# A change to a kernel

A Trainium2 kernel in raw Bass. Each change is traced through the code before it is run; then its result is given, and at the end why.

## The inputs

From the reference program:

~~~python
kernel_name = 'mk_adaln_ffn_d2_seqx_r8_8e9ffb'
~~~

The reference program's inputs, by name, type and shape:

~~~text
x: float32 [128, 32, 128]
cond_8: float32 [128, 8]
L0_cond_W_base: float32 [128, 128]
L0_cond_b_base: float32 [128]
L0_cond_As: float32 [8, 16, 128]
L0_cond_Bs: float32 [8, 128, 16]
L0_ffn_kernel: bfloat16 [128, 128]
L0_ffn_input_scale: float32 [1]
L0_ffn_kernel_scale: float32 [1]
L0_ffn_bias: bfloat16 [128]
L1_cond_weight: float32 [8, 128, 128]
L1_cond_mask: float32 [128, 128]
L1_cond_bias: float32 [128]
L1_ffn_ln1_g: float32 [128]
L1_ffn_ln1_b: float32 [128]
L1_ffn_ln2_g: float32 [128]
L1_ffn_ln2_b: float32 [128]
L1_ffn_wq: float32 [128, 128]
L1_ffn_bq: float32 [128]
L1_ffn_wk: float32 [128, 128]
L1_ffn_bk: float32 [128]
L1_ffn_wv: float32 [128, 128]
L1_ffn_bv: float32 [128]
L1_ffn_wo: float32 [128, 128]
L1_ffn_bo: float32 [128]
L1_ffn_gate_w: float32 [128, 8]
L1_ffn_gate_b: float32 [8]
L1_ffn_w1: float32 [8, 128, 512]
L1_ffn_b1: float32 [8, 512]
L1_ffn_w2: float32 [8, 512, 128]
L1_ffn_b2: float32 [8, 128]
~~~

## The kernel

This version passes the check below. Parts that the changes do not touch are left out, as marked.

~~~python
from contextlib import ExitStack
import numpy as np
import concourse.bass as bass
from concourse import mybir
F32 = mybir.dt.float32
BF16 = mybir.dt.bfloat16
U32 = mybir.dt.uint32
ALU = mybir.AluOpType
ACT = mybir.ActivationFunctionType
AX = mybir.AxisListType
P = 128
B, S, H = 128, 32, 128
N_TOK = B * S
G = 8
R = 16
LORA_SCALE = 2.0
NH, D = 16, 8
E, F = 8, 512
EPS = 1e-5
CHUNK = 512
NC = N_TOK // CHUNK
CB = CHUNK // S
NG = CHUNK // P
GB = P // S
HQ = 4
NI = H // 32
FB = F // P
ROW = 2 * H + 1
REGION = N_TOK + P
NT = (N_TOK + E * (P - 1)) // P
SNAP = 6
NT1 = SNAP * (CHUNK // P) - (E - 1)
NT2 = NT - NT1
NF1, NF2 = -(-NT1 // 4), -(-NT2 // 4)
NEARLY = 2
PAD_ID = 65536
FP8_MAX_IN = 464.0
F32_MAX = 3.4028234e38
MIX_BANK = (1, 2, 1, 3)
FIRST_STEPS, FIRST_PAIR = 24, 19
SECOND_STEPS, SECOND_PAIR = 20, 15
SETUP_STEPS = 13
W1_WIDTH = F + FB + H
NDMA = 8
# ... lines 45 to 57 stand in the diff
    ctx = ExitStack()
# ... lines 59 to 65 stand in the diff
            wo_mm xp ln2 rstd2 nmr2 hn2 resid tr2 hn2_t gate_mm pick rank_mm ids ids_cast slot scattered
            sched1 sched2 pads rows_in0 rows_in1 rows_in2 rows_in3 w1_in0 w1_in1 w1_in2 w1_in3 w1_copy t_tr t_xt mid_mm relu_a relu_v out_mm
            tiles_tr1 tiles_tr2 res fin stored0 stored1 stored2 stored3 held_pe held_dve held_pool""".split()
        sem = {n: ctx.enter_context(nc.semaphore(n)) for n in names}
        def wait(eng, name, value):
            if isinstance(value, int) and value <= 0:
                return
            eng.wait_ge(sem[name], value)
        def wait_turn(eng, name, s, u, turns):
            wait(eng, f"{name}{u}", (16 // turns) * (s - u) + 16)
        def hold(eng, name):
            eng.sem_inc(sem[name], 1)
        pk = [sb(f"pack{n}_sb", [P, w]) for n, w in enumerate(WIDTH)]
        col = {}
        for n, part in enumerate(PACK):
            at = 0
            for name, w in part:
                col[name] = pk[n][:, at:at + w]
                at += w
        k8_in = sb("k8_in", [P, H], BF16)
        bias8_in = sb("bias8_in", [P, 1], BF16)
        k8f = sb("k8f", [P, H])
        k8_magic = sb("k8_magic", [P, H])
        k8_guard = sb("k8_guard", [P, H])
        k8 = sb("k8", [P, H], BF16)
        bias8f = sb("bias8f", [P, 1])
        r_in = sb("r_in", [P, 1])
        r_k = sb("r_k", [P, 1])
        s_out = sb("s_out", [P, 1])
        bk_mask = sb("bk_mask", [P, HQ])
        minus_half = sb("minus_half", [P, NG])
        ones_b = sb("ones_b", [P, P], BF16)
        upper_b = sb("upper_b", [P, P], BF16)
        pad = sb("pad", [P, ROW])
# ... lines 100 to 173 left out
        so = ctx.enter_context(nc.psum_tensor("so", [P, 4, 512], F32))
        dn = [ctx.enter_context(nc.psum_tensor(f"d{n}", [P, 512], F32)) for n in range(4)]
# ... lines 176 to 180 left out
        def gates(m):
            return dn[3] if isinstance(m, int) and m >= NC - 2 else dn[0]
        def turned_back(j):
            return dn[3] if isinstance(j, int) and j == NC - 1 else dn[1]
        def heads_out(h):
            return so[:, :, :].rearrange("p b (g h s) -> p (b g) h s", g=NG, h=HQ)[:, :, h, :]
        def setup_dve(dve):
            done = sem["setup"]
# ... lines 189 to 198 left out
        def setup_k8_dve(dve):
            done = sem["setup"]
            dve.wait_ge(sem["in8"], 32)
            dve.tensor_scalar(k8f[:, :], k8_in[:, :], r_k[:, 0:1], None, ALU.mult).then_inc(done, 1)
            dve.wait_ge(done, 7)
            dve.tensor_scalar(k8_magic[:, :].bitcast(U32), k8f[:, :].bitcast(U32), 0x7F800000, None,
                              ALU.bitwise_and).then_inc(done, 1)
            dve.tensor_scalar(k8_guard[:, :], k8f[:, :], F32_MAX / FP8_MAX_IN, 0.0, ALU.mult,
                              ALU.mult).then_inc(done, 1)
            dve.wait_ge(done, 9)
            dve.tensor_scalar(k8_magic[:, :], k8_magic[:, :], 2.0 ** -6, 1.5 * 2.0 ** 20, ALU.max,
                              ALU.mult).then_inc(done, 1)
            dve.wait_ge(done, 10)
            dve.tensor_tensor(k8_magic[:, :], k8_magic[:, :], k8_guard[:, :], ALU.add).then_inc(done, 1)
            dve.wait_ge(done, 11)
            dve.tensor_tensor(k8f[:, :], k8f[:, :], k8_magic[:, :], ALU.add).then_inc(done, 1)
            dve.wait_ge(done, 12)
            dve.tensor_tensor(k8[:, :], k8f[:, :], k8_magic[:, :], ALU.subtract).then_inc(done, 1)
            dve.wait_ge(done, 13)
        def setup2_dve(dve):
            done = sem["setup2"]
# ... lines 220 to 226 left out
        def split_dve(dve, n, bias, count):
            done = sem["split"]
# ... lines 229 to 239 left out
        def split_mix_dve(dve):
            dve.memset(sel_b[:, :], 0.0).then_inc(sem["sel"], 1)
            dve.wait_ge(sem["sel"], 1)
            for u in range(3):
                dve.memset(sel_b[32 * u:32 * u + 1, :], 1.0).then_inc(sem["sel"], 1)
            split_dve(dve, 0, col["mix_bias"], 0)
        def split_out_dve(dve):
            dve.wait_ge(sem["bias_mm"], 1)
            dve.tensor_tensor(bo2[:, :], so[:, 0, 0:H], col["bo"], ALU.add).then_inc(sem["setup2"], 1)
            dve.wait_ge(sem["setup2"], 5)
# ... lines 250 to 262 left out
        def bank_mid(s, k):
            n = 0 if k < 3 else 2
            return dn[n][:, (k % 3) * P:(k % 3 + 1) * P] if side(s) == 0 else so[:, n, (k % 3) * P:(k % 3 + 1) * P]
        def bank_turn(s):
            return dn[1][:, 0:P] if side(s) == 0 else so[:, 1, 0:P]
        def bank_out(s):
            n = 2 if s < NT1 else 3
            return dn[n][:, P:P + H] if side(s) == 0 else so[:, n, P:P + H]
# ... lines 271 to 277 left out
        def pad_rows(eng, e):
            eng.wait_ge(sem["consts"], 10)
# ... lines 280 to 282 left out
        def moe_sp(sp):
            expert = expert_words(sp)
            def load_rows(s):
                u = s % 4
                table, n = (rows1_u, s) if s < NT1 else (rows2_u, s - NT1)
                row = sp.value_load(table[0:1, n:n + 1], min_val=0, max_val=E * REGION)
                wait(sp, "res", s - 3)
                wait(sp, "t_tr", s - 3)
                wait(sp, f"stored{u}", 4 * (s - u) - 16)
                sp.dma_start(rin[s % 8][:, :], routed[bass.ds(row, P), :]).then_inc(sem[f"rows_in{u}"], 16)
            def load_w1(s):
                u = s % 4
                wait(sp, "res", s - 3)
                wait(sp, "mid_mm", s - 3)
                wait(sp, "relu_a", 3 * (s - 3))
                wait(sp, "relu_v", s - 3)
                sp.dma_start(w1s[u][:, :], w1[bass.ds(expert(s) * P, P), :]).then_inc(sem[f"w1_in{u}"], 16)
            sp.wait_ge(sem["sched1"], FIRST_STEPS)
            sp.wait_ge(sem["scattered"], 16 * NG * SNAP)
            for s in range(NT1):
# ... lines 303 to 305 left out
                if s >= NT1 - E // 2:
                    pad_rows(sp, s - (NT1 - E // 2))
            sp.wait_ge(sem["sched2"], SECOND_STEPS)
            sp.wait_ge(sem["pads"], 16 * (E + 1))
            sp.wait_ge(sem["scattered"], 16 * NG * NC)
            for s in range(NT1, NT):
                load_rows(s)
        def moe_pe(pe):
# ... lines 314 to 322 left out
            def hidden(s):
# ... lines 324 to 332 left out
                for k in range(FB):
# ... lines 334 to 336 left out
                    mm = pe.matmul(bank_mid(s, k), w1s[s % 4][:, k * P:(k + 1) * P], xt[s % 2][:, :], start=True, stop=True)
                mm.then_inc(sem["mid_mm"], 1)
            def output(s):
# ... lines 340 to 346 left out
                for k in range(FB):
                    mm = pe.matmul(bank_out(s), mid[s % 2][:, k, :], col["w2"][:, bass.ds(e * F + k * H, H)],
                                   start=(k == 0), stop=(k == FB - 1))
                mm.then_inc(sem["out_mm"], 1)
# ... lines 351 to 357 left out
        def pairs_pe(pe, bank, name):
            for k in range(2):
                mm = pe.transpose(bank[0:1, k * P:(k + 1) * P], sched["pair"][:, k:k + 1], col["ident"])
            mm.then_inc(sem[name], 1)
# ... lines 362 to 379 left out
        def tables_dve(dve):
# ... lines 381 to 418 left out
            def first_b():
                wait(dve, "tiles_tr1", 1)
                packed(link1, dn[2], rows1_u, eights1_u, t["fours1"], NT1, NF1)
# ... lines 422 to 435 left out
            def second_b():
                wait(dve, "tiles_tr2", 1)
                packed(link2, dn[3], rows2_u, eights2_u, t["fours"], NT2, NF2)
# ... lines 439 to 504 left out
                u = s % 4
                wait_turn(pool, "rows_in", s, u, 4)
                wait(pool, "t_tr", s + 1)
                weights(pool, s)
                wait(pool, "fin", s - 3)
                hold(pool, "held_pool")
                pool.tensor_tensor(res[u][:, :], rin[s % 8][:, H:2 * H], w1s[u][:, F + FB:], ALU.add).then_inc(sem["res"], 1)
            def store(s):
                u = s % 4
                wait(pool, "res", s + 1)
                wait(pool, "fin", s + 1)
                hold(pool, "held_pool")
                pool.indirect_dma_start(out, bass.IndirectOffsetOnAxis(rin[s % 8][:, 2 * H:ROW].bitcast(U32), 0), ob[u][:, :], None,
                                        bounds_check=N_TOK - 1, oob_is_err=False).then_inc(sem[f"stored{u}"], 16)
            def step(s):
                if not ends(s) and not ends(s + 1):
                    residual(s + 2)
                store(s)
            return residual, store, step
        block = ctx.enter_context(nc.Block())
        def run(eng, iteration, between=None):
            iteration(0, None, None, None, 0)
            if between:
                between(eng)
            iteration(1, 0, None, None, 1)
            iteration(2, 1, 0, None, 0)
            loops = (NC - 3) // 2
            with eng.Fori(0, loops) as i:
                for u in range(2):
                    m = 2 * i + u
                    iteration(m + 3, m + 2, m + 1, m, (u + 1) % 2)
            for m in range(2 * loops, NC):
                iteration(*(c if c < NC else None for c in (m + 3, m + 2, m + 1)), m, (m + 1) % 2)
        @block.sync
# ... lines 539 to 551 stand in the diff
            run(sp, iteration)
            sp.wait_ge(sem["consts"], 10)
            sp.dma_start(routed[E * REGION:E * REGION + P, :], pad[:, :]).then_inc(sem["pads"], 16)
            moe_sp(sp)
        @block.tensor
        def _(pe):
            turn, hidden, output, step = moe_pe(pe)
            def late(m):
                return isinstance(m, int) and m >= NC - 2
# ... lines 561 to 567 stand in the diff
                return pe.matmul(bank[:, :], sel_b[0:96, :], b3[0:96, n, :].unsqueeze(1).to_broadcast([96, NG, H]),
                                 start=True, stop=False, skip_group_check=True)
            def scores(j, blocks):
                for g in range(NG):
                    for b in range(GB):
                        for i in blocks:
                            f = slice(32 * i, 32 * i + 32)
                            mm = pe.matmul(so[32 * b:32 * b + 32, i, g * P:(g + 1) * P],
                                           qt[f, (g * GB + b) * S:(g * GB + b + 1) * S],
                                           kx[f, g * GB + b, :, :].rearrange("p h s -> p (h s)"),
                                           start=True, stop=True, tile_position=(32 * i, 32 * b))
                            if (g, b) == (NG - 1, GB - 1):
                                mm.then_inc(sem["s_mm"], 1)
            def values(groups_of):
                for g in groups_of:
                    for b in range(GB):
                        f = slice(32 * b, 32 * b + 32)
                        for i in range(NI):
                            mm = pe.matmul(so[32 * i:32 * i + 32, b, g * P:(g + 1) * P],
                                           v[f, g, 32 * i:32 * i + 32], pt[f, i, g * P:(g + 1) * P],
                                           start=True, stop=True, tile_position=(32 * b, 32 * i))
                return mm
            def coded(a, n):
                wait(pe, "q8", 2 * (a + 1))
                wait(pe, "wb_out", 4 * a + 2)
                if n is not None:
                    wait(pe, "hn_t", n + 1)
                if isinstance(a, int) and a == 0:
                    pe.wait_ge(sem["setup"], SETUP_STEPS)
                pe.matmul(dn[2][:, :], k8[:, :], q8[:, :], start=True, stop=True).then_inc(sem["y_mm"], 1)
            def iteration(a, n, j, m, p):
                q = 1 - p
                if a is not None:
                    wait_turn(pe, "x_in", a, p, 2)
                    wait(pe, "q_out", a - 1)
                    pe.matmul(dn[0][:, :], col["lora_a"], xb[:, p, :], start=True, stop=True).then_inc(sem["h_mm"], 1)
                if m is not None:
                    wait(pe, "rcx", m + 1)
                    wait(pe, "kx_out", HQ * min(m + 2, NC) if isinstance(m, int) else HQ * (m + 2))
                    if isinstance(m, int) and m == NC - 1:
                        wait(pe, "slot", 5 * m)
                    for g in range(NG):
                        mm = pe.transpose(turned_back(m)[:, g * P:(g + 1) * P],
                                          rc[:, g * NH:(g + 1) * NH, :].rearrange("p h d -> p (h d)"), col["ident"])
                    mm.then_inc(sem["rt_mm"], 1)
                if a is not None:
                    wait(pe, "y_out", a)
                    pe.matmul(dn[2][:, :], col["w_base"], xb[:, p, :], start=True, stop=False)
                if m is not None:
                    wait(pe, "v_out", m + 2 if not isinstance(m, int) else min(m + 2, NC))
                    wait(pe, "hn2_t", m)
                    if isinstance(m, int) and m == 0:
                        pe.wait_ge(sem["split"], 6)
                    if isinstance(m, int) and m == NC - 1:
                        wait(pe, "o_t", m + 1)
                    bias(dn[3], 1)
                    wait(pe, "o_t", m + 1)
                    for g in range(NG):
                        mm = pe.matmul(dn[3][:, g * P:(g + 1) * P], o_t[:, g, :, :].rearrange("p b s -> p (b s)"),
                                       col["wo"], start=False, stop=(g == NG - 1), skip_group_check=True)
                    mm.then_inc(sem["wo_mm"], 1)
                if a is not None:
                    wait(pe, "hs", a + 1)
                    pe.matmul(dn[2][:, :], col["lora_b"], hs[:, :], start=False, stop=True).then_inc(sem["u_mm"], 1)
# ... lines 632 to 639 left out
                if n is not None:
                    wait(pe, "hs", a + 1 if a is not None else NC)
                    wait(pe, "q_out", n)
                    if isinstance(n, int) and n == 0:
                        pe.wait_ge(sem["split"], 3)
                        pe.wait_ge(sem["sel"], 4)
                    bias(dn[0], 0)
                    wait(pe, "x1", n + 1)
                    wait(pe, "wb_out", 4 * (n + 1))
                    for g in range(NG):
                        for b in range(GB):
                            c = g * GB + b
                            mm = pe.matmul(dn[0][32 * b:32 * b + 32, g * P:(g + 1) * P],
                                           x1[:, q, c * S:(c + 1) * S], wb[:, c, :], start=False,
                                           stop=(c == CB - 1), skip_group_check=True)
                    mm.then_inc(sem["z_mm"], 1)
                if a is not None:
                    wait(pe, "ybd", a + 1)
                    wait(pe, "wb_out", 4 * a)
                    if m is not None:
                        wait(pe, "o_t", m + 1)
                    elif n is not None:
                        wait(pe, "kx_out", HQ * n)
                    pe.wait_ge(sem["mix_masked"], 1)
                    mix(a, 0)
                if j is not None:
                    wait(pe, "o_t", j)
                    wait(pe, "q_out", j + 1)
                    wait(pe, "kx_out", HQ * (j + 1))
                    if isinstance(j, int) and j == 0:
                        pe.wait_ge(sem["setup2"], 5)
                    hold(pe, "held_pe")
                    scores(j, range(0, 2))
                    scores(j, range(2, NI))
                if a is not None:
                    wait(pe, "u_out", a + 1)
                    mix(a, 1)
                if m is not None:
                    wait(pe, "hn2", NG * (m + 1))
                    wait(pe, "xp", m + 1)
                    for g in range(NG):
                        mm = pe.transpose(dn[3][:, g * P:(g + 1) * P], rows[:, g, 0:H], col["ident"])
# ... lines 682 to 687 stand in the diff
                if late(m) and m == NC - 1:
                    step(4)
                if m is not None:
                    wait(pe, "hn2_t", m + 1)
                    if n is not None:
                        wait(pe, "z", n + 1)
                    else:
                        wait(pe, "slot", 5 * m)
                    for g in range(NG):
                        mm = pe.matmul(gates(m)[:, g * E:(g + 1) * E], hn2_t[:, g * P:(g + 1) * P], col["gate_w"],
                                       start=True, stop=True)
                    mm.then_inc(sem["gate_mm"], 1)
                if a is not None:
                    if m is not None:
                        wait(pe, "hn2_t", m + 1)
                    elif n is not None:
                        wait(pe, "v_out", n)
                    mix(a, 3)
                if late(m) and m == NC - 1:
                    step(5)
                if n is not None:
                    wait(pe, "hn", NG * (n + 1))
                    wait(pe, "wb_out", 4 * a + 2 if a is not None else 4 * NC)
                    wait(pe, "y_out", a if a is not None else NC)
                    for g in range(NG):
                        mm = pe.transpose(dn[2][:, g * P:(g + 1) * P], hn[:, g * P:(g + 1) * P], col["ident"])
                    mm.then_inc(sem["hn_tr"], 1)
                if m is not None:
                    wait(pe, "pick", 6 * (m + 1))
                    pe.matmul(gates(m)[:, 64:64 + NG * E], upper_b[:, :], oh_b[:, :, :].rearrange("p g e -> p (g e)"),
                              start=True, stop=False, skip_group_check=True)
                    for g in range(NG):
                        mm = pe.matmul(gates(m)[:, 64 + (g + 1) * E:64 + (NG + 1) * E].rearrange("p (g e) -> p g e", e=E),
                                       ones_b[:, :], oh_b[:, g, :].unsqueeze(1).to_broadcast([P, NG - g, E]),
                                       start=False, stop=(g == NG - 1), skip_group_check=True)
                    mm.then_inc(sem["rank_mm"], 1)
                if late(m) and m == NC - 2:
# ... lines 725 to 727 left out
                    pairs_pe(pe, dn[2], "tiles_tr1")
                if n is not None:
                    wait(pe, "hn_t", n + 1)
                    wait(pe, "wb_out", 4 * a + 3 if a is not None else 4 * NC)
                    pe.matmul(dn[1][:, :], col["wk"], hn_t[:, :], start=True, stop=True).then_inc(sem["qkv_mm"], 1)
# ... lines 733 to 736 left out
                    for g in range(NG):
                        mm = pe.transpose(dn[3][:, g * P:(g + 1) * P], x1[:, q, g * P:(g + 1) * P], col["ident"])
                    mm.then_inc(sem["x1_tr"], 1)
# ... lines 740 to 748 left out
                if n is not None:
                    if m is not None:
                        wait(pe, "slot", 5 * m + 2)
                    pe.matmul(dn[0][:, :], col["wq"], hn_t[:, :], start=True, stop=True).then_inc(sem["qkv_mm"], 1)
                if a is not None and not (isinstance(a, int) and a == 0):
                    coded(a, n)
                if n is not None:
                    wait(pe, "x1_tok", n + 1)
                    for g in range(NG):
                        mm = pe.matmul(dn[3][:, g * P:(g + 1) * P], hn_t[:, g * P:(g + 1) * P], col["wv"],
                                       start=True, stop=True)
                    mm.then_inc(sem["qkv_mm"], 1)
                if isinstance(a, int) and a == 1:
                    pe.wait_ge(sem["setup2"], 1)
                    pe.matmul(so[:, 0, 0:H], bv_b[:, :], col["wo"], start=True, stop=True).then_inc(sem["bias_mm"], 1)
                if late(m) and m == NC - 2:
                    pe.wait_ge(sem["in3"], 16)
                    output(0)
            pe.wait_ge(sem["in0"], 16)
            run(pe, iteration)
            for s in range(6, 10):
                step(s)
            wait(pe, "sched2", SECOND_PAIR)
            pairs_pe(pe, dn[3], "tiles_tr2")
            for s in range(10, NT1):
                step(s)
            turn(NT1)
            hidden(NT1)
            turn(NT1 + 1)
            for s in range(NT1, NT):
                step(s)
        @block.scalar
        def _(act):
            normed, relu, step = moe_act(act)
            def exponentials(j, blocks):
                for i in blocks:
                    wait(act, "ssub", NI * j + i + 1)
                    act.activation(pr[:, i, :], pr[:, i, :], ACT.Exp, scale=float(D) ** -0.5).then_inc(sem["sexp"], 1)
            def mix_out(a, k):
                wait(act, "wb_mm", 4 * a + k + 1)
                wait(act, "z_mm", a)
                act.activation(wb[:, :, 32 * k:32 * k + 32].rearrange("p b (u o) -> p b u o", u=2),
                               dn[MIX_BANK[k]][:, :].rearrange("p (u o b) -> p b u o", u=2, o=16),
                               ACT.Copy).then_inc(sem["wb_out"], 1)
            def masked(h):
                act.activation(kx[:, :, h, :], dn[1][:, :].rearrange("p (b s) -> p b s", s=S), ACT.Identity,
                               bias=bk_mask[:, h:h + 1], scale=col["mask_h"][:, h:h + 1]).then_inc(sem["kx_out"], 1)
            def coded(a):
                wait(act, "y_mm", a + 1)
                wait(act, "yb2", a)
# ... lines 799 to 804 stand in the diff
            def iteration(a, n, j, m, p):
                q = 1 - p
                last = isinstance(m, int) and m == NC - 1
                if a is not None:
                    wait(act, "u_mm", a + 1)
                    act.activation(ub[:, :], dn[2][:, :], ACT.Identity, bias=col["b_base"]).then_inc(sem["u_out"], 1)
                    wait(act, "u_out", a + 1)
                    wait(act, "pow2", a)
                    wait(act, "guard", a)
                    act.activation(uv[:, :], ub[:, :], ACT.Copy, scale=r_in[:, 0:1]).then_inc(sem["uv"], 1)
                    wait(act, "gv", a)
                    act.activation(uvs[:, :], ub[:, :], ACT.Copy, scale=r_in20[:, 0:1]).then_inc(sem["uvs"], 1)
                    mix_out(a, 0)
                if n is not None:
                    wait(act, "ln1", 2 * NG * n + NG)
                    wait(act, "xp", n - 1)
                    act.activation(z[:, q, :], dn[0][:, :], ACT.Copy).then_inc(sem["z"], 1)
                if last:
                    relu(1)
                    normed(2)
                    relu(2)
                    normed(3)
                    step(2)
                if m is not None:
                    wait(act, "nmr2", m + 1)
                    wait(act, "scattered", 16 * NG * m)
                    for g in range(NG):
                        act.activation(rows[:, g, 0:H], xp[:, g * P:(g + 1) * P], ACT.Identity,
                                       bias=nmr2[:, g:g + 1], scale=rs2[:, 1, g:g + 1]).then_inc(sem["hn2"], 1)
                if j is not None:
                    exponentials(j, range(0, 1))
                if a is not None:
                    mix_out(a, 1)
                if last:
                    step(3)
                if m is not None:
                    wait(act, "tr2", m + 1)
                    wait(act, "gate_mm", m)
                    act.activation(hn2_t[:, :], dn[3][:, :], ACT.Identity, bias=col["ln2_b"],
# ... lines 844 to 857 left out
                if isinstance(a, int) and a == 0:
                    coded(a)
                if n is not None:
                    wait(act, "hn_tr", n + 1)
                    wait(act, "qkv_mm", 3 * n)
                    act.activation(hn_t[:, :], dn[2][:, :], ACT.Identity, bias=col["ln1_b"],
# ... lines 864 to 869 left out
                    exponentials(j, range(3, NI))
                if n is not None:
                    wait(act, "qkv_mm", 3 * n + 1)
                    wait(act, "s_mm", NI * n)
                    for h in range(2):
                        masked(h)
                    wait(act, "x1_tr", n + 1)
                    wait(act, "resid", n - 1)
                    act.activation(x1_tok[:, q, :], dn[3][:, :], ACT.Copy).then_inc(sem["x1_tok"], 1)
                    for h in range(2, HQ):
                        masked(h)
                if j is not None:
                    wait(act, "pv_mm", j + 1)
                    wait(act, "o_t", j)
                    act.activation(acc[:, :, :], heads_out(0), ACT.Copy,
                                   scale=col["mask_h"][:, 0:1]).then_inc(sem["diag0"], 1)
                if n is not None:
                    wait(act, "qkv_mm", 3 * n + 2)
                    act.activation(qt[:, :], dn[0][:, :], ACT.Identity, bias=col["bq"]).then_inc(sem["q_out"], 1)
                if j is not None:
                    wait(act, "recip", j + 1)
                    wait(act, "rt_mm", j)
                    act.activation(rc[:, :, :], r64[:, :].unsqueeze(2).to_broadcast([P, NG * NH, D]),
                                   ACT.Copy).then_inc(sem["rcx"], 1)
                if a is not None and not (isinstance(a, int) and a == 0):
                    coded(a)
                if isinstance(m, int) and m == NC - 2:
                    normed(0)
                    relu(0)
                    normed(1)
                if n is not None:
                    wait(act, "qkv_mm", 3 * n + 3)
                    wait(act, "pv_mm", n)
# ... lines 903 to 910 stand in the diff
                step(s)
                if s >= NT1 - E // 2 - 3 and s < NT1 - 3:
                    pad_rows(act, E // 2 + s - (NT1 - E // 2 - 3))
            normed(NT1)
            normed(NT1 + 1)
            relu(NT1)
            for s in range(NT1, NT):
                step(s)
        @block.vector
        def _(dve):
            setup_dve(dve)
            first_pair, first_b, second_a, second_b = tables_dve(dve)
            relu, finish, step = moe_dve(dve)
            def norm(stats, mean_var, src, signal, count):
                for g in range(NG):
                    dve.bn_stats(stats[:, g, :], src(g)).then_inc(sem[signal], 1)
                wait(dve, signal, 2 * NG * count + NG)
                hold(dve, "held_dve")
                for g in range(NG):
                    dve.bn_aggr(mean_var[:, g, :], stats[:, g, :]).then_inc(sem[signal], 1)
            def pick(m):
                sums, first, order = (gates(m)[:, 128 * u:128 * u + NG * E].rearrange("p (g e) -> p g e", e=E)
                                      for u in (1, 2, 3))
                wait(dve, "gate_mm", m + 1)
                dve.tensor_tensor(sums, gates(m)[:, 0:NG * E].rearrange("p (g e) -> p g e", e=E),
                                  over_groups(col["gate_b"]), ALU.add).then_inc(sem["pick"], 1)
                wait(dve, "pick", 6 * m + 1)
                dve.tensor_reduce(lmax[:, :], sums, AX.X, ALU.max).then_inc(sem["pick"], 1)
                wait(dve, "pick", 6 * m + 2)
                dve.tensor_tensor(first, sums, lmax[:, :].unsqueeze(2).to_broadcast([P, NG, E]),
                                  ALU.is_equal).then_inc(sem["pick"], 1)
                wait(dve, "pick", 6 * m + 3)
                dve.tensor_tensor(order, first, over_groups(col["rank8"]), ALU.mult).then_inc(sem["pick"], 1)
# ... lines 944 to 972 left out
                                  m16.unsqueeze(2).to_broadcast([P, NG * HQ, S]),
                                  ALU.subtract).then_inc(sem["ssub"], 1)
            def other_head(j, h):
                wait(dve, "diag", 3 * j + h - 1)
                dve.scalar_tensor_tensor(acc[:, :, :], heads_out(h), col["mask_h"][:, h:h + 1], acc[:, :, :],
                                         ALU.mult, ALU.add).then_inc(sem["diag"], 1)
            def turned(j, i):
                wait(dve, "sexp", NI * j + i + 1)
                wait(dve, "pv_mm", j)
                dve.transpose(pt[:, i, :], pr[:, i, :]).then_inc(sem["st"], 1)
            def adapted(a):
                wait(dve, "h_mm", a + 1)
                wait(dve, "u_mm", a)
                dve.tensor_tensor(hs[:, :].rearrange("p (b s) -> p b s", s=S),
                                  dn[0][:, :].rearrange("p (b s) -> p b s", s=S),
                                  col["lora_w"][:, bass.ds(a * CB, CB)].unsqueeze(2).to_broadcast([P, CB, S]),
                                  ALU.mult).then_inc(sem["hs"], 1)
            def power(a):
                wait(dve, "uv", a + 1)
                wait(dve, "q8", 2 * a)
                dve.tensor_scalar(magic[:, :].bitcast(U32), uv[:, :].bitcast(U32), 0x7F800000, 0x00400000,
                                  ALU.bitwise_and, ALU.bitwise_or).then_inc(sem["pow2"], 1)
            def eighth(a):
                wait(dve, "pow2", a + 1)
                wait(dve, "gv", a + 1)
                dve.scalar_tensor_tensor(gv[:, :], magic[:, :], 1.5 * 2.0 ** -6, gv[:, :], ALU.max,
                                         ALU.add).then_inc(sem["q8"], 1)
                wait(dve, "q8", 2 * a + 1)
                wait(dve, "y_mm", a)
                dve.scalar_tensor_tensor(q8[:, :], magic[:, :], 1.5 * 2.0 ** -6, gv[:, :], ALU.max,
                                         ALU.subtract).then_inc(sem["q8"], 1)
            def iteration(a, n, j, m, p):
                q = 1 - p
# ... lines 1006 to 1012 stand in the diff
                    wait(dve, "diag", 3 * (m + 1))
                    wait(dve, "rt_mm", m + 1)
                    wait(dve, "wo_mm", m)
                    dve.tensor_tensor(o_t[:, :, :, :].rearrange("p g b s -> p b g s"),
                                      acc[:, :, :].rearrange("p (b g) s -> p b g s", b=GB),
                                      turned_back(m)[:, :].rearrange("p (g b s) -> p b g s", g=NG, b=GB),
                                      ALU.mult).then_inc(sem["o_t"], 1)
                if last:
                    finish(0)
# ... lines 1022 to 1029 stand in the diff
                    wait(dve, "wo_mm", m + 1)
                    wait(dve, "z", m + 1)
                    wait(dve, "resid", m)
                    wait(dve, "hn2", NG * m)
                    dve.tensor_tensor(xp[:, :], dn[3][:, :], z[:, q, :], ALU.add).then_inc(sem["xp"], 1)
                    wait(dve, "xp", m + 1)
                    norm(bn2, mv2, lambda g: xp[:, g * P:(g + 1) * P], "ln2", m)
                if n is not None:
                    wait(dve, "z_mm", n + 1)
                    norm(bn, mv, lambda g: dn[0][:, g * P:(g + 1) * P], "ln1", n)
                if last:
                    relu(1)
                    finish(1)
                    relu(2)
                if m is not None:
                    wait(dve, "rstd2", 2 * (m + 1))
                    dve.scalar_tensor_tensor(nmr2[:, :], mv2[:, :, 0], -1.0, rs2[:, 1, :], ALU.mult,
                                             ALU.mult).then_inc(sem["nmr2"], 1)
                if last:
                    step(2)
# ... lines 1050 to 1055 stand in the diff
                    wait(dve, "rstd1", 2 * (n + 1))
                    dve.scalar_tensor_tensor(nmr[:, :], mv[:, :, 0], -1.0, rs[:, 1, :], ALU.mult,
                                             ALU.mult).then_inc(sem["nmr1"], 1)
                if j is not None:
                    shifted(j, 1)
                    turned(j, 0)
                    shifted(j, 2)
                if last:
                    step(4)
                if m is not None:
                    pick(m)
                if last:
                    step(5)
                if j is not None:
                    shifted(j, 3)
                if early:
                    first_pair()
                if j is not None:
                    turned(j, 1)
                    turned(j, 2)
                if m is not None:
                    rank(m, p)
                if j is not None:
                    turned(j, 3)
                if m is not None:
                    place(m)
                if early:
                    first_b()
                if a is not None:
                    eighth(a)
                if isinstance(a, int) and a == 1:
                    split_out_dve(dve)
                if j is not None:
# ... lines 1089 to 1113 left out
        def _(pool):
            pool.memset(minus_half[:, :], -0.5).then_inc(sem["consts"], 1)
            pool.memset(pad[:, 0:2 * H], 0.0).then_inc(sem["consts"], 1)
            pool.memset(pad[:, 2 * H:ROW].bitcast(U32), PAD_ID).then_inc(sem["consts"], 1)
            pool.memset(ybd[:, :, :], 0.0).then_inc(sem["consts"], 1)
            for n in range(4):
                pool.memset(sched[f"c{n}"][:, :], 0.0).then_inc(sem["consts"], 1)
            pool.memset(sched["fours"][:, :], 0.0).then_inc(sem["consts"], 1)
            pool.memset(sched["fours1"][:, :], 0.0).then_inc(sem["consts"], 1)
            pool.wait_ge(sem["consts"], 10)
# ... lines 1124 to 1130 left out
            def summed(j, half):
                e32 = pr[:, 2 * half:2 * half + 2, :].rearrange("p i (n s) -> p (i n) s", s=S)
                f = slice(32 * half, 32 * half + 32)
                wait(pool, "sexp", NI * j + 2 * half + 2)
                pool.tensor_tensor(t16[:, f, :], e32[:, :, 0:16], e32[:, :, 16:32], ALU.add).then_inc(sem["sums"], 1)
                wait(pool, "sums", 6 * j + 3 * half + 1)
                pool.tensor_tensor(t8[:, f, :], t16[:, f, 0:8], t16[:, f, 8:16], ALU.add).then_inc(sem["sums"], 1)
                wait(pool, "sums", 6 * j + 3 * half + 2)
                wait(pool, "rsum", j)
                pool.tensor_tensor(t4[:, f, :], t8[:, f, 0:4], t8[:, f, 4:8], ALU.add).then_inc(sem["sums"], 1)
            def iteration(a, n, j, m, p):
                q = 1 - p
                if isinstance(a, int) and a == 0:
                    pool.wait_ge(sem["in1"], 16)
                if a is not None:
                    wait(pool, "wb_mm", 4 * a)
                    hold(pool, "held_pool")
                    pool.tensor_tensor(ybd[:, :, :],
                                       col["y_rep"][:, bass.ds(a * CB, CB)].unsqueeze(1).to_broadcast([P, 16, CB]),
                                       col["mask_o"].unsqueeze(2).to_broadcast([P, 16, CB]),
                                       ALU.mult).then_inc(sem["ybd"], 1)
                if m is not None:
                    rstd(rs2, mv2, "rstd2", "ln2", m)
                    if isinstance(m, int) and m == SNAP:
# ... lines 1155 to 1178 left out
                early, last = (isinstance(m, int) and m == k for k in (NC - 2, NC - 1))
# ... lines 1180 to 1204 left out
                    wait(pool, "x1_tr", a - 1)
                    pool.tensor_tensor(x1[:, p, :], xb[:, p, :], yb2[:, :], ALU.add).then_inc(sem["x1"], 1)
            run(pool, iteration)
            store(6)
            for s in range(7, NT1):
                step(s)
            residual(NT1)
            residual(NT1 + 1)
            for s in range(NT1, NT):
                step(s)
            for u in range(4):
                pool.wait_ge(sem[f"stored{u}"], 16 * ((NT - u + 3) // 4))
def shape_constants():
    p = np.arange(P)
    c = {
        "ident": np.eye(P),
        "mask_o": (p[:, None] // G == np.arange(16)),
        "mask_h": (p[:, None] % 32 // D == np.arange(HQ)),
        "upper": (p[:, None] < p[None, :]),
        "ids": p[:, None] + P * np.arange(N_TOK // P),
        "region": np.broadcast_to(REGION * np.arange(E), (P, E)),
        "rank8": np.broadcast_to(E - np.arange(E), (P, E)),
        "tile_no": p[:, None],
        "tile_at": P * p[:, None],
        "octal": np.broadcast_to(8 ** (np.arange(4 * NF2) % 4), (P, 4 * NF2)),
        "expert_no": np.broadcast_to(np.arange(E), (P, E)),
    }
    return {k: np.ascontiguousarray(x, np.float32) for k, x in c.items()}
def kernel(**inputs):
    import concourse.bacc as bacc
    from concourse.bass_utils import run_bass_kernel_spmd
    a = {k: np.asarray(x) for k, x in inputs.items()}
    def rows(x):
# ... lines 1238 to 1243 stand in the diff
    parts = shape_constants() | {
        "lora_a": a["L0_cond_As"].reshape(P, H).T,
        "w_base": a["L0_cond_W_base"].T,
        "lora_b": a["L0_cond_Bs"].transpose(0, 2, 1).reshape(P, H),
        "lora_w": np.repeat(a["cond_8"].T, R, axis=0),
        "b_base": column(a["L0_cond_b_base"]),
# ... lines 1250 to 1257 stand in the diff
        "ln2_g": column(a["L1_ffn_ln2_g"]), "ln2_b": column(a["L1_ffn_ln2_b"]),
        "bq": column(a["L1_ffn_bq"]), "bk": column(a["L1_ffn_bk"]),
        "mix_bias": rows(a["L1_cond_bias"]), "bv": column(a["L1_ffn_bv"]), "bo": rows(a["L1_ffn_bo"]),
        "gate_b": rows(a["L1_ffn_gate_b"]),
# ... lines 1262 to 1268 stand in the diff
    arrays["kernel8"] = np.ascontiguousarray(a["L0_ffn_kernel"])
    arrays["bias8"] = np.ascontiguousarray(a["L0_ffn_bias"].reshape(P, 1))
    nc = bacc.Bacc("TRN2", target_bir_lowering=False, num_devices=1)
    dram = {name: nc.dram_tensor(name, x.shape, mybir.dt.from_np(x.dtype), kind="ExternalInput").ap()
            for name, x in arrays.items()}
    out = nc.dram_tensor("out", (N_TOK, H), F32, kind="ExternalOutput").ap()
    build(nc, dram["x_t"], [dram[f"pack{n}"] for n in range(len(PACK))], dram["w1"], dram["kernel8"], dram["bias8"], out)
    r = run_bass_kernel_spmd(nc, [arrays], core_ids=[0])
    return np.asarray(r.results[0]["out"]).reshape(B, S, H)
~~~

## The check

Each version is built for the chip and then run in the instruction-level simulator with its race detector on. The run must end, and the outputs must be finite and agree with the reference within bounds. A version can fail by a data race, a semaphore race, a deadlock, NaN or inf, wrong values, a read of memory that it has not written, or a refusal by the build. The simulator fills memory that was never written with NaN and refuses most reads of bytes that still belong to an earlier tile. The race detector takes semaphore waits and drains, with what follows from them, as order. Queue order serves between TensorE's matmuls and transposes, except in the row-tile case below; on another engine it does not order a compute instruction's write after an earlier compute instruction's read, whatever the distance. It also counts as data races, when nothing orders them, two engines on one PSUM bank and 32-partition quadrant, reads included; two matmuls from different row tiles of one tiling mode into one bank and quadrant; and two Pool instructions in which different Q7 cores both read or both write the same 16 partitions, the cores being counted from each operand's start partition. A wait on an engine's compute instruction covers its earlier compute instructions. Most reads of SBUF or PSUM bytes last written under another tensor's name are refused, padding included.

## Change 1, to the kernel above

~~~diff
--- before.py
+++ after.py
@@ -45,13 +45,14 @@
 PACK = [
     [("lora_a", H), ("w_base", H), ("lora_b", H), ("lora_w", B), ("b_base", 1), ("s_in", 1), ("s_k", 1),
      ("mix_bias", H)],
-    [("mask_o", 16), ("y_rep", B), ("mix_w", G * H), ("mix_mask", G * H)],
+    [("mask_o", 16), ("y_rep", B), ("mix_w0", G * H // 2), ("mix_mask0", G * H // 2)],
     [("ident", P), ("wq", H), ("wk", H), ("wv", H), ("wo", H), ("gate_w", E), ("ln1_g", 1), ("ln1_b", 1),
      ("ln2_g", 1), ("ln2_b", 1), ("bq", 1), ("bk", 1), ("mask_h", HQ), ("bv", 1), ("bo", H),
      ("gate_b", E), ("upper", P), ("ids", N_TOK // P), ("region", E), ("rank8", E), ("tile_no", 1),
      ("tile_at", 1), ("expert_no", E), ("octal", 4 * NF2)],
     [("w2", E * F)],
     [("w1b", E * W1_WIDTH)],
+    [("mix_w1", G * H // 2), ("mix_mask1", G * H // 2)],
 ]
 WIDTH = [sum(w for _, w in part) for part in PACK]
 def build(nc, x_t, packs, w1, kernel8, bias8, out):
@@ -59,7 +60,7 @@
     with ctx:
         def sb(name, shape, dt=F32):
             return ctx.enter_context(nc.sbuf_tensor(name, shape, dt))
-        names = """in0 in1 in2 in3 in4 in8 consts mix_masked setup setup2 split sel bias8_out bias_mm x_in0 x_in1
+        names = """in0 in1 in2 in3 in4 in5 in8 consts mix_masked setup setup2 split sel bias8_out bias_mm x_in0 x_in1
             h_mm hs u_mm u_out uv uvs pow2 guard gv q8 y_mm y_out yb2 x1 ybd wb_mm wb_out
             pieces z_mm x1_tr x1_tok z ln1 rstd1 nmr1 hn hn_tr hn_t qkv_mm q_out kx_out v_out
             s_mm smax ssub sexp st sums rsum recip rcx pv_mm rt_mm diag0 diag o_t
@@ -539,13 +540,15 @@
         def _(sp):
             sp.dma_start(pk[0][:, :], packs[0]).then_inc(sem["in0"], 16)
             sp.dma_start(xb[:, 0, :], x_t[:, 0:CHUNK]).then_inc(sem["x_in0"], 16)
+            sp.dma_start(pk[1][:, :], packs[1]).then_inc(sem["in1"], 16)
+            sp.dma_start(pk[5][:, :], packs[5]).then_inc(sem["in5"], 16)
             sp.dma_start(k8_in[:, :], kernel8).then_inc(sem["in8"], 16)
             sp.dma_start(bias8_in[:, :], bias8).then_inc(sem["in8"], 16)
             def iteration(a, n, j, m, p):
                 if a is not None and not (isinstance(a, int) and a == 0):
                     wait(sp, "x1", a - 1)
                     sp.dma_start(xb[:, p, :], x_t[:, bass.ds(a * CHUNK, CHUNK)]).then_inc(sem[f"x_in{p}"], 16)
-                if isinstance(a, int) and a < 3:
+                if isinstance(a, int) and 0 < a < 3:
                     sp.dma_start(pk[a + 1][:, :], packs[a + 1]).then_inc(sem[f"in{a + 1}"], 16)
                 if isinstance(a, int) and a == NC - 1:
                     sp.dma_start(pk[4][:, :], packs[4]).then_inc(sem["in4"], 16)
@@ -561,7 +564,7 @@
             def mix(a, k):
                 for u in range(2):
                     blk = 2 * k + u
-                    mm = pe.matmul(dn[MIX_BANK[k]][:, u * 256:(u + 1) * 256], col["mix_w"][:, blk * P:(blk + 1) * P],
+                    mm = pe.matmul(dn[MIX_BANK[k]][:, u * 256:(u + 1) * 256], col[f"mix_w{k // 2}"][:, (blk % 4) * P:(blk % 4 + 1) * P],
                                    ybd[:, :, :].rearrange("p o b -> p (o b)"), start=True, stop=True)
                 mm.then_inc(sem["wb_mm"], 1)
             def bias(bank, n):
@@ -682,6 +685,7 @@
                     mm.then_inc(sem["tr2"], 1)
                 if a is not None:
                     wait(pe, "wb_out", 4 * a + 1)
+                    pe.wait_ge(sem["mix_masked"], 2)
                     mix(a, 2)
                 if isinstance(a, int) and a == 0:
                     coded(a, n)
@@ -799,6 +803,8 @@
                 act.activation(yb[:, :], dn[2][:, :], ACT.Copy, scale=s_out[:, 0:1]).then_inc(sem["y_out"], 1)
                 wait(act, "y_out", a + 1)
                 if isinstance(a, int) and a == 0:
+                    act.wait_ge(sem["in8"], 32)
+                    act.activation(bias8f[:, :], bias8_in[:, :], ACT.Copy).then_inc(sem["bias8_out"], 1)
                     act.wait_ge(sem["bias8_out"], 1)
                 wait(act, "x1", a)
                 act.activation(yb2[:, :], yb[:, :], ACT.Identity, bias=bias8f[:, 0:1]).then_inc(sem["yb2"], 1)
@@ -903,8 +909,6 @@
                     act.activation(v[:, :, :], groups(dn[3][:, :]), ACT.Copy).then_inc(sem["v_out"], 1)
             def between(act):
                 act.wait_ge(sem["setup2"], 4)
-            act.wait_ge(sem["in8"], 32)
-            act.activation(bias8f[:, :], bias8_in[:, :], ACT.Copy).then_inc(sem["bias8_out"], 1)
             act.wait_ge(sem["setup"], 6)
             run(act, iteration, between)
             for s in range(4, NT1):
@@ -1006,7 +1010,6 @@
                 early, last = (isinstance(m, int) and m == k for k in (NC - 2, NC - 1))
                 if isinstance(a, int) and a == 0:
                     split_mix_dve(dve)
-                    setup_k8_dve(dve)
                 if m is not None:
                     other_head(m, 3)
                 if m is not None:
@@ -1022,8 +1025,10 @@
                 if a is not None:
                     adapted(a)
                 if isinstance(a, int) and a == 0:
-                    dve.wait_ge(sem["in1"], 16)
-                    dve.tensor_tensor(col["mix_w"], col["mix_w"], col["mix_mask"], ALU.mult).then_inc(sem["mix_masked"], 1)
+                    for half, landed in enumerate(("in1", "in5")):
+                        dve.wait_ge(sem[landed], 16)
+                        w = col[f"mix_w{half}"]
+                        dve.tensor_tensor(w, w, col[f"mix_mask{half}"], ALU.mult).then_inc(sem["mix_masked"], 1)
                 if isinstance(a, int) and a == 1:
                     setup2_dve(dve)
                 if m is not None:
@@ -1050,6 +1055,8 @@
                     step(3)
                 if a is not None:
                     power(a)
+                if isinstance(a, int) and a == 0:
+                    setup_k8_dve(dve)
                 if j is not None:
                     shifted(j, 0)
                 if n is not None:
@@ -1238,6 +1245,8 @@
         return np.broadcast_to(x.reshape(1, -1), (P, x.size))
     def column(x):
         return x.reshape(P, 1)
+    mix_w = a["L1_cond_weight"].reshape(G, 8, 16, H).transpose(2, 0, 1, 3).reshape(P, G * H)
+    mix_mask = np.repeat(a["L1_cond_mask"].reshape(8, 16, H).transpose(1, 0, 2), G, axis=0).reshape(P, G * H)
     w1 = a["L1_ffn_w1"].transpose(1, 0, 2)
     b1 = a["L1_ffn_b1"].reshape(E, FB, P).transpose(2, 0, 1)
     b2 = np.broadcast_to(a["L1_ffn_b2"], (P, E, H))
@@ -1250,8 +1259,8 @@
         "s_in": rows(a["L0_ffn_input_scale"]),
         "s_k": rows(a["L0_ffn_kernel_scale"]),
         "y_rep": np.tile(a["cond_8"].T, (16, 1)),
-        "mix_w": a["L1_cond_weight"].reshape(G, 8, 16, H).transpose(2, 0, 1, 3).reshape(P, G * H),
-        "mix_mask": np.repeat(a["L1_cond_mask"].reshape(8, 16, H).transpose(1, 0, 2), G, axis=0).reshape(P, G * H),
+        "mix_w0": mix_w[:, 0:G * H // 2], "mix_mask0": mix_mask[:, 0:G * H // 2],
+        "mix_w1": mix_w[:, G * H // 2:], "mix_mask1": mix_mask[:, G * H // 2:],
         "wq": a["L1_ffn_wq"], "wk": a["L1_ffn_wk"], "wv": a["L1_ffn_wv"], "wo": a["L1_ffn_wo"],
         "gate_w": a["L1_ffn_gate_w"],
         "ln1_g": column(a["L1_ffn_ln1_g"]), "ln1_b": column(a["L1_ffn_ln1_b"]),
@@ -1262,7 +1271,7 @@
         "w2": a["L1_ffn_w2"].reshape(E, FB, P, H).transpose(2, 0, 1, 3).reshape(P, E * F),
     }
     arrays = {f"pack{n}": np.ascontiguousarray(np.concatenate([parts[name] for name, _ in part], axis=1))
-              for n, part in enumerate(PACK[:4])}
+              for n, part in enumerate(PACK) if n != 4}
     arrays["w1"] = np.ascontiguousarray(np.concatenate([w1, b1, b2], axis=2).transpose(1, 0, 2)).reshape(E * P, W1_WIDTH)
     arrays["pack4"] = np.ascontiguousarray(arrays["w1"].reshape(E, P, W1_WIDTH).transpose(1, 0, 2)).reshape(P, E * W1_WIDTH)
     arrays["x_t"] = np.ascontiguousarray(a["x"].reshape(N_TOK, H).T)
~~~

### Trace

1. The diff, hunk by hunk.
 - PACK: `mix_w` and `mix_mask` split into halves. `mix_w0`/`mix_mask0` stay in pack 1 and `mix_w1`/`mix_mask1` go to a new pack 5.
 - Names: new semaphore `in5`.
 - SP: packs 1 and 5 are issued before `k8_in`. The per-iteration load is now guarded by `0 < a < 3`.
 - PE `mix`: operand becomes `mix_w{k // 2}`, block `blk % 4`.
 - PE: `wait_ge(mix_masked, 2)` before `mix(a, 2)`.
 - ACT: the `bias8f` copy and the `in8` wait move from before `run` into `coded(0)`.
 - DVE: `setup_k8_dve` moves from after `split_mix_dve` to after `power(0)`. Masking becomes two instructions.
 - Host: arrays sliced in half, and the pack comprehension becomes `if n != 4`.

2. Host arrays and widths. G*H = 1024, so pack 1 is 16+128+512+512 = 1168 and pack 5 is 512+512 = 1024. The sum, 2192, equals the old 16+128+1024+1024, so SBUF does not grow. `arrays` holds packs 0, 1, 2, 3, 5 from the comprehension and pack 4 from its own line. `build` receives `dram[f"pack{n}"]` for six values of n, and all exist. The `pk` loop enumerates WIDTH and makes `pk[5]`, and the `col` loop gives it both names. `parts` has every name outside pack 4.

3. Indices in `mix`. k=0 gives blk 0, 1 from `mix_w0` at 0 and 128. k=1 gives blk 2, 3 at 256 and 384. k=2 gives blk 4, 5, which become `mix_w1` blocks 0, 1, old columns 512 to 767. k=3 gives 6, 7, blocks 2, 3, old columns 768 to 1023. The host slices at 512, so each matmul sees the old numbers. The operand is [128, 128] in SBUF and the moving side is unchanged.

4. Is each pack loaded exactly once? Pack 0 and now 1 and 5 load up front. At a=1 `pk[2]` loads on `in2`, at a=2 `pk[3]` on `in3`, and at a=NC-1=7 `pk[4]` on `in4`. At a=0 nothing loads, so `in1` ends at 16. Each of `in1` and `in5` has a single DMA and a wait for 16. The Trainium skill's page on DMA says only the full 16 means that all data landed, and both waits ask for that.

5. Could Pool read `y_rep` or `mask_o` too early? It runs `pool.wait_ge(sem["in1"], 16)` at a=0, and both names remain in pack 1. The DVE masking writes only the `mix_w0` columns of that tensor, disjoint from 0 to 143. This closes.

6. Masking and PE. DVE waits `in1` at 16, writes `mix_w0` and counts `mix_masked` to 1; then it waits `in5`, writes `mix_w1` and counts to 2. Both increments come from one engine's in-order instructions, so the value 1 has one meaning. PE waits 1 before `mix(a, 0)`; `mix(a, 1)` follows on the same queue and reads only `mix_w0`. PE waits 2 before `mix(a, 2)`, and `mix(a, 3)` follows. In the Fori trips the semaphore stays at 2, so the absolute waits pass. Nothing writes either weight half again in the printed lines. No hazard remains.

7. Does the moved `setup_k8_dve` keep its counts? `setup_dve` leaves 6, as shown by ACT's `wait_ge(setup, 6)` and by the first inner wait `wait_ge(done, 7)` after one increment. Steps 7 to 13 are seven instructions: multiply, and, guard, max, add, add, subtract. That ends at SETUP_STEPS = 13. PE's `coded(0)` waits 13 before reading `k8`. The inner `in8` wait of 32 covers both small DMAs together.

8. Could the move deadlock? DVE at a=0 now runs the split, `adapted(0)`, masking, `power(0)`, then k8 setup, then `eighth(0)`.
 - `adapted(0)` needs `h_mm` 1: the first PE matmul, after `in0` and `x_in0`.
 - `power(0)` needs `uv` 1: ACT after `u_mm` 1, which needs `hs` 1. ACT's `pow2` wait for a=0 is dropped as value 0, and so is `guard`. ACT begins after `setup` 6, which `setup_dve` supplies.
 - PE in between waits `ybd` 1 (Pool, `in1`), `mix_masked` 1, `u_out` 1, `wb_out` 1, `mix_masked` 2. None needs k8.
 - PE `coded(0)` then needs `q8` 2, `wb_out` 2 and `setup` 13.
 - ACT `mix_out(0, 1)` needs `wb_mm` 2, which PE gives before `coded`.
 - Some of Pool's lines before `run` are left out. Even a wait there for `setup` 13 would be met, since nothing DVE does up to k8 setup at a=0 waits on a Pool result in the printed lines.
 The chain has no cycle.

9. What ordering left with the early k8 block? Its wait at 13 also covered the split instructions. The next DVE instructions now are `adapted(0)` writing `hs`, the two masks writing `pk[1]` and `pk[5]`, and `power(0)` writing `magic`. None of these names belongs to the split (`sel_b`, `b3` and its temporaries). The reuse of split temporaries comes at a=1, and the wait at 13 still stands at the end of k8 setup in a=0. PE reads of `b3` and `sel_b` carry their own `split` 3 and `sel` 4 waits. `r_k`, read by the k8 multiply, was written in `setup_dve`; the `sel` wait in the split comes after it on DVE and covers it.

10. ACT's moved copy. At a=0, `coded` waits `in8` 32, writes `bias8f`, waits `bias8_out` 1, then reads `bias8f[:, 0:1]` as bias. For a of 1 or more only reads occur. Is there an earlier reader? The printed code has `bias8f` only in this function. The `in8` wait dropped from the front guarded only this copy, since DVE has its own. DMA into `bias8_in` waits on nothing.

11. Does the second mask still sit safely beside its neighbours? In-place `tensor_tensor` with both inputs in the same tensor starts at partition 0 in both, so no quadrant mismatch arises. Both are float32 SBUF operands, legal for VectorE.

12. Weighing. No printed line gives a race, a cycle or a wrong index. The riskiest new access is `mix(a, 2)` reading `mix_w1`, closed by `pe.wait_ge(sem["mix_masked"], 2)` behind DVE's `in5` wait; next is PE's read of the later-written `k8`, closed by the `setup` wait at 13. The left-out split, Pool and setup lines hold the remaining doubt. The forecast is that the version passes.

Verdict before the run: it passes the check (chance of passing: 92 in 100).

### Result

The version passed the check. It also gave the right result on a Trainium2 chip.

## Why change 1 passed

A near version deadlocked:

~~~text
DeadlockException: Deadlock detected!
simulate(): machine quiescent with 11 timeline(s) still parked — deadlock:
  Core 0: DVE waits for PE, PE waits for DVE.
  The program has branches, so an instruction said to be still to come may never run.
  Core 0: DVE is stuck at I-5237 (BNStats, kernel.py:930): z_mm (Sem135) is 0 and must be >= 2. PE I-974 (Matmult, kernel.py:655) would add 1, but comes 25 instructions after I-943, where PE is stuck; 5 more instructions would add to it.
[cut]
~~~

From that version to this one:

~~~diff
--- before.py
+++ after.py
@@ -1026,8 +1026,8 @@
                     adapted(a)
                 if isinstance(a, int) and a == 0:
-                    for n, landed in enumerate(("in1", "in5")):
+                    for half, landed in enumerate(("in1", "in5")):
                         dve.wait_ge(sem[landed], 16)
-                        w = col[f"mix_w{n}"]
-                        dve.tensor_tensor(w, w, col[f"mix_mask{n}"], ALU.mult).then_inc(sem["mix_masked"], 1)
+                        w = col[f"mix_w{half}"]
+                        dve.tensor_tensor(w, w, col[f"mix_mask{half}"], ALU.mult).then_inc(sem["mix_masked"], 1)
                 if isinstance(a, int) and a == 1:
                     setup2_dve(dve)
~~~

The easiest place to break is the new masking loop inside the DVE's `iteration(a, n, j, m, p)`. By Python's scoping rule, a loop variable called `n` rebinds the parameter of that name for the rest of the function.

The near version wrote `for n, landed in enumerate(("in1", "in5"))`. In the first call, `iteration(0, None, None, None, 0)`, `n` leaves that loop as 1, so `if n is not None:` holds. DVE then runs `wait(dve, "z_mm", n + 1)`, that is 2, and `norm(...)`. The message shows exactly this: DVE stuck at a BNStats with `z_mm` at 0 and `must be >= 2`. The PE matmul that would add 1 comes 25 instructions after PE's stuck point. PE's own wait is cut from the message; likely it is in `coded(0, n)`, on `q8` or `setup` 13, since `power(0)`, `setup_k8_dve` and `eighth(0)` all come later on DVE.

This version names the variable `half`. `n` stays None at a=0, the norm block is skipped, and DVE reaches the work PE needs. The split itself holds: `pe.wait_ge(sem["mix_masked"], 2)` stands before `mix(a, 2)`, the first read of `mix_w1`, and `dve.wait_ge(sem[landed], 16)` before each mask. PE waits for `setup` 13 before reading `k8`.

The trace in hindsight. The forecast was right. Step 8 decided it: its DVE order at a=0 goes from masking to `power(0)` with no norm between, which is true only because the loop variable is `half`. The trace never tested that name against the parameter `n`, so the place of the near failure was passed over. Steps 3, 6 and 7 close the halves' indices, the `mix_masked` counts and `setup` 13. Step 9 rested on left-out split lines for the temporaries, and step 8 on left-out Pool lines; the pass found no race or deadlock there, and the chip result was right.

To carry over. When a loop is added inside an emitting function whose arguments decide which blocks are built, check that its loop variables do not reuse an argument's name that later `is not None` tests or wait values read.
